# A change to a kernel

A Trainium2 kernel in raw Bass. Each change is traced through the code before it is run; then its result is given, and at the end why.

## The inputs

From the reference program:

~~~python
kernel_name = 'mk_gnn_ffn_d2_gnn_r8_ddf2d8'
~~~

The reference program's inputs, by name, type and shape:

~~~text
x: float32 [1250, 512]
src: int32 [21250]
dst: int32 [21250]
L0_gnn_Wl0: float32 [512, 512]
L0_gnn_bl0: float32 [512]
L0_gnn_Wr0: float32 [512, 512]
L0_gnn_Wl1: float32 [512, 512]
L0_gnn_bl1: float32 [512]
L0_gnn_Wr1: float32 [512, 512]
L0_ffn_w_q: float32 [512, 512]
L0_ffn_keys: float32 [8, 256, 2, 32]
L0_ffn_weight_down_embed: float32 [8192, 512]
L0_ffn_weight_up_embed: float32 [8192, 512]
L1_gnn_W1: float32 [512, 512]
L1_gnn_b1: float32 [512]
L1_gnn_W2: float32 [512, 512]
L1_gnn_b2: float32 [512]
L1_ffn_r_w1: float32 [512, 128]
L1_ffn_r_b1: float32 [128]
L1_ffn_r_w2: float32 [128, 3]
L1_ffn_r_b2: float32 [3]
L1_ffn_wq0: float32 [512, 512]
L1_ffn_wk0: float32 [512, 512]
L1_ffn_wv0: float32 [512, 512]
L1_ffn_wo0: float32 [512, 512]
L1_ffn_wq1: float32 [512, 512]
L1_ffn_wk1: float32 [512, 256]
L1_ffn_wv1: float32 [512, 256]
L1_ffn_wo1: float32 [512, 512]
L1_ffn_wq2: float32 [512, 512]
L1_ffn_wk2: float32 [512, 64]
L1_ffn_wv2: float32 [512, 64]
L1_ffn_wo2: float32 [512, 512]
~~~

## The kernel

This version passes the check below. Parts that the changes do not touch are left out, as marked.

~~~python
from contextlib import ExitStack
import concourse.bass as bass
from concourse import mybir
FP32 = mybir.dt.float32
BF16 = mybir.dt.bfloat16
FP16 = mybir.dt.float16
I32 = mybir.dt.int32
U32 = mybir.dt.uint32
ALU = mybir.AluOpType
ACT = mybir.ActivationFunctionType
X = mybir.AxisListType.X
NODES, D = 1250, 512
ROWS = 125
TILES = NODES // ROWS
FC = D // 128
EDGES = 21250
EROWS = 125
PER = 5
GROUPS = EDGES // (EROWS * PER)
WIN = 46
SLOTS = TILES + 1
WINDOWS = -(-NODES // WIN)
ADJ_W = NODES + WIN
OH_W = NODES + 3
HEADS, DKEY, KEYS, TOPK = 8, 32, 256, 16
GRID = TOPK * TOPK
DHEAD = 64
LN_EPS = 1e-5
BN_SCALE = float(1.0 / (1.0 + 1e-5) ** 0.5)
REPLACED = -3.0e38
TAKEN = -1.0e38
FREE = 1
GELU_A, GELU_C = 0.044715, 0.7978845608028654
KV_OPTS = (8, 4, 1)
SC = [(0, 512), (512, 1024), (1024, NODES)]
TB = [(0, 4), (4, 8), (8, TILES)]
def build(nc, a, out):
    ctx = ExitStack()
    with ctx:
        def sb(name, shape, dt=FP32):
            return ctx.enter_context(nc.sbuf_tensor(name, shape, dt))
        def sem(name):
            return ctx.enter_context(nc.semaphore(name))
        ds = bass.ds
# ... lines 45 to 47 left out
        xs = sb("xs", [128, TILES, D])
        wA = sb("wA", [128, FC, D])
        wB = sb("wB", [128, FC, D])
        wC = sb("wC", [128, FC, D])
        wD = sb("wD", [128, FC, D])
        wdT = sb("wdT", [128, FC, GRID])
        wu = sb("wu", [128, 2, D])
        sim = sb("sim", [128, HEADS, KEYS])
        grid = sb("grid", [128, HEADS, GRID])
        left = sb("left", [128, HEADS, GRID])
        row = sb("row", [128, D])
        colA = sb("colA", [128, FC, ROWS])
        colB = sb("colB", [128, FC, ROWS])
# ... lines 61 to 93 left out
        nmax = sb("nmax", [128, HEADS])
        psum_p = sb("psum_p", [128, HEADS])
        rinv = sb("rinv", [128, HEADS])
        ps = ctx.enter_context(nc.psum_tensor("ps", [128, 8, 512], FP32))
        xsf = xs[:, :, :].rearrange("p t n -> p (t n)")
        EG = EROWS * PER
# ... lines 100 to 119 left out
        def words(t):
            return t[:, :, :].rearrange("p a b -> p (a b)")
# ... lines 122 to 126 left out
        adjf = adj[:, :, :].rearrange("p a b -> p (a b)")
        vals = adjf[:, 0:TILES * D].rearrange("p (t n) -> p t n", n=D)
        probs = [adjf[0:ROWS, 5120 + 1250 * i:6370 + 1250 * i] for i in range(2)]
        probT = [adjf[0:ROWS, 7620 + 1250 * i:8870 + 1250 * i].rearrange("p (t n) -> p t n", n=ROWS) for i in range(2)]
        attn = adjf[0:ROWS, 10120:10632]
        outs = adjf[0:ROWS, 10632:11144]
        regAf = regA[:, :, :].rearrange("p t n -> p (t n)")
        keyT = regAf[:, 0:FC * NODES].rearrange("p (c n) -> p c n", n=NODES)
        x4T = regBf[:, 0:FC * NODES].rearrange("p (c n) -> p c n", n=NODES)
        rw1 = wdT[:, :, 0:128]
        def cols(bank):
            return ps[:, bank, 0:FC * ROWS].rearrange("p (c n) -> p c n", n=ROWS)
        psAgg, psTr, psQ = cols(0), cols(1), cols(3)
        psOut = ps[0:ROWS, 2, :]
# ... lines 141 to 146 left out
        def psS(i, c):
            return ps[0:ROWS, 3 * i + c, 0:SC[c][1] - SC[c][0]]
        def psSall(i):
            return ps[0:ROWS, 3 * i:3 * i + 3, :].rearrange("p a b -> p (a b)")[:, 0:NODES]
        psPT = ps[0:ROWS, 6, :]
        psPV = ps[0:ROWS, 7, :]
# ... lines 153 to 224 left out
        n_aggT = sem("n_aggT")
# ... lines 226 to 228 left out
        x3_done = sem("x3_done")
# ... lines 230 to 232 left out
        x4_tr = sem("x4_tr")
        x4_trT = sem("x4_trT")
# ... lines 235 to 242 left out
        kv_arrived = sem("kv_arrived")
        kv_ready = sem("kv_ready")
        qo_arrived = sem("qo_arrived")
        qo_ready = sem("qo_ready")
        k_cols = sem("k_cols")
        k_k = sem("k_k")
        k_kS = sem("k_kS")
        k_v = sem("k_v")
        k_vS = sem("k_vS")
        a_cols = sem("a_cols")
        a_q = sem("a_q")
        a_qT = sem("a_qT")
        a_s = sem("a_s")
        a_max = sem("a_max")
        a_exp = sem("a_exp")
        a_pt = sem("a_pt")
        a_ptS = sem("a_ptS")
        a_ptS2 = sem("a_ptS2")
        a_pv = sem("a_pv")
        a_dve = sem("a_dve")
        a_norm = sem("a_norm")
        a_otr = sem("a_otr")
        a_oT = sem("a_oT")
        a_o = sem("a_o")
        a_out = sem("a_out")
        stored = sem("stored")
        out_free = sem("out_free")
        FREED = (
# ... lines 271 to 273 left out
            n_aggT, x3_done, x4_tr, x4_trT, k_kS, k_v, k_vS, a_pt, a_ptS, a_ptS2,
            a_exp, a_o, a_out, out_free)
        block = ctx.enter_context(nc.Block())
        def w_view(ap):
            return ap.rearrange("(f p) n -> p f n", p=128)
        @block.sync
        def _(sp):
            sp.dma_start(src_i, a["src"].rearrange("(g e) -> g e", e=EG)).then_inc(edges_in, 16)
            sp.dma_start(dst_i, a["dst"].rearrange("(g e) -> g e", e=EG)).then_inc(edges_in, 16)
            sp.dma_start(regA[0:ROWS, :, :], a["x"].rearrange("(t p) n -> p t n", p=ROWS)).then_inc(x_in, 16)
            for freed in FREED:
                sp.sem_inc(freed, FREE)
            sp.dma_start(wA[:, :, :], w_view(a["Wl0T"])).then_inc(sage0_in, 16)
            sp.dma_start(wB[:, :, :], w_view(a["Wr0T"])).then_inc(sage0_in, 16)
            for i, n in enumerate(("bl0", "bl1", "b2")):
                sp.dma_start(biases[32 * i:32 * i + 1, :], a[n].rearrange("(o n) -> o n", o=1)).then_inc(bias_in, 16)
            sp.dma_start(wC[:, :, :], w_view(a["Wl1T"])).then_inc(sage1_in, 16)
            sp.dma_start(wD[:, :, :], w_view(a["Wr1T"])).then_inc(sage1_in, 16)
            sp.dma_start(wdT[:, :, :], w_view(a["wdT"][:, 0:GRID])).then_inc(expert_in, 16)
            sp.dma_start(wu[:, :, :], a["wu"][0:GRID, :].rearrange("(e p) n -> p e n", p=128)).then_inc(expert_in, 16)
            sp.dma_start(b1c[:, :], a["b1c"]).then_inc(b1_in, 16)
            sp.dma_start(rb1[:, :], a["rb1"].rearrange("(p o) -> p o", o=1)).then_inc(b1_in, 16)
            sp.dma_start(rw2[:, :], a["rw2"]).then_inc(b1_in, 16)
            sp.dma_start(rb2[:, :], a["rb2"].rearrange("(o n) -> o n", o=1)).then_inc(b1_in, 16)
            sp.wait_ge(s0_dense, TILES + FREE)
            sp.dma_start(wA[:, :, :], w_view(a["wq"])).then_inc(peer_in, 16)
            sp.wait_ge(keys_zero, 1)
            for h in range(HEADS):
                b = h % 4
                sp.dma_start(keyb[32 * b:32 * b + 32, h // 4, KEYS * b:KEYS * b + KEYS],
                             a["keysT"][0, h]).then_inc(peer_in, 16)
            with sp.Fori(0, TILES) as t:
                sp.wait_ge(x1_norm, t + FREE)
                sp.dma_start(xres[0:ROWS, :], a["x"].rearrange("(t p) n -> p t n", p=ROWS)[:, ds(t, 1), :]
                             ).then_inc(x_again, 16)
            sp.wait_ge(s1_dense, TILES + FREE)
            sp.dma_start(wC[:, :, :], w_view(a["W1"])).then_inc(gin_in, 16)
            sp.dma_start(wD[:, :, :], w_view(a["W2"])).then_inc(gin_in, 16)
            sp.wait_ge(f_hid, TILES + FREE)
            sp.dma_start(rw1, w_view(a["rw1"])).then_inc(router_in, 16)
            sp.wait_ge(r_sel, 1)
            sel = sp.value_load(seli[0:1, 0:1], min_val=0, max_val=2)
            for i, n_kv in enumerate(KV_OPTS):
                reps = HEADS // n_kv
                with sp.If(sel == i):
                    for w, n in ((wA, "wk"), (wB, "wv")):
                        for f in range(FC):
                            for r in range(reps):
                                dst = w[:, f, :].rearrange("p (k r d) -> p k r d", r=reps, d=DHEAD)[:, :, r, :]
                                sp.dma_start(dst, w_view(a[f"{n}{i}"])[:, f, :].rearrange("p (k d) -> p k d", d=DHEAD)
                                             ).then_inc(kv_arrived, 16)
                    sp.wait_ge(n_dense, TILES)
                    sp.dma_start(wC[:, :, :], w_view(a[f"wq{i}"])).then_inc(qo_arrived, 16)
                    sp.dma_start(wD[:, :, :], w_view(a[f"wo{i}"])).then_inc(qo_arrived, 16)
                    sp.wait_ge(kv_arrived, 16 * 2 * reps * FC)
            sp.sem_inc(kv_ready, 1)
            sp.wait_ge(qo_arrived, 32)
            sp.sem_inc(qo_ready, 1)
            with sp.Fori(0, TILES) as t:
                sp.wait_ge(a_out, t + 1 + FREE)
                sp.dma_start(out.rearrange("(t p) n -> p t n", p=ROWS)[:, ds(t, 1), :], outs).then_inc(stored, 16)
                sp.wait_ge(stored, 16 * t + 16)
                sp.sem_inc(out_free, 1)
            sp.wait_ge(stored, 16 * TILES)
        @block.gpsimd
        def _(g):
            nc.gpsimd.memset(ident[:, :], 0.0).then_inc(consts_set, 1)
            nc.gpsimd.memset(nhalf[:, :], -0.5).then_inc(consts_set, 1)
            nc.gpsimd.memset(ones_b[:, :], 1.0).then_inc(consts_set, 1)
            nc.gpsimd.memset(ones_r[:, :], 1.0).then_inc(consts_set, 1)
            g.wait_ge(consts_set, 4)
            nc.gpsimd.affine_select(out=ident[:, :], in_=ident[:, :], compare_op=ALU.not_equal, fill=1.0, base=0,
# ... lines 346 to 348 left out
            nc.gpsimd.iota(iota_w, pattern=[[1, WIN]], base=0, channel_multiplier=0,
                           allow_small_or_imprecise_dtypes=True).then_inc(iotas_set, 1)
            nc.gpsimd.memset(adjf, 0.0).then_inc(adj_zero, 1)
            def inv_std(n, dve_sem, dve_at, sem_out, b):
                g.wait_ge(dve_sem, dve_at)
                g.nop(nofuse=True)
                nc.gpsimd.tensor_scalar(rstd[0:ROWS, b:b + 1], mv[0:ROWS, b, 1:2], LN_EPS, None, ALU.add
                                        ).then_inc(sem_out, 1)
                g.wait_ge(sem_out, n + 1)
                nc.gpsimd.tensor_tensor(rstd[0:ROWS, b:b + 1], rstd[0:ROWS, b:b + 1], nhalf[0:ROWS, 0:1], ALU.pow
                                        ).then_inc(sem_out, 1)
# ... lines 360 to 413 left out
            def coefficients(t):
                g.wait_ge(b_pS, t + 1 + FREE)
                g.wait_ge(g_done, t + 1 + FREE)
                nc.gpsimd.tensor_tensor(coef[:, :], coef[:, :], gelu[:, :], ALU.mult).then_inc(b_coef, 1)
            def residual2(t):
                g.wait_ge(b_upS, t + 1 + FREE)
                nc.gpsimd.tensor_tensor(xs[0:ROWS, ds(t, 1), :], xs[0:ROWS, ds(t, 1), :], ups[0:ROWS, :].unsqueeze(1),
                                        ALU.add).then_inc(x2_done, 1)
# ... lines 422 to 452 left out
            with g.Fori(0, TILES) as t:
                g.wait_ge(x4_trT, TILES + FREE)
                g.wait_ge(k_v, t + FREE)
                g.nop(nofuse=True)
                nc.gpsimd.tensor_copy(colB[:, :, :], x4T[:, :, ds(t * ROWS, ROWS)]).then_inc(k_cols, 1)
            g.wait_ge(k_v, TILES + FREE)
            with g.Fori(0, TILES) as t:
                g.wait_ge(a_o, t + FREE)
                g.nop(nofuse=True)
                nc.gpsimd.tensor_copy(colB[:, :, :], x4T[:, :, ds(t * ROWS, ROWS)]).then_inc(a_cols, 1)
        @block.scalar
        def _(act):
            with act.Fori(0, TILES) as t:
                act.wait_ge(s0_tr, t + 1 + FREE)
                act.wait_ge(s0_dense, t + FREE)
                nc.scalar.copy(colB[:, :, :], psTr).then_inc(s0_trT, 1)
                act.wait_ge(s0_dense, t + 1 + FREE)
                nc.scalar.activation(regB[0:ROWS, ds(t, 1), :], psOut.unsqueeze(1), ACT.Relu).then_inc(s0_out, 1)
            def rows_T(t):
                act.wait_ge(s1_tr, t + 1)
                act.wait_ge(f_q, t + FREE)
                nc.scalar.copy(colB[:, :, :], psTr).then_inc(s1_trT, 1)
            def front(t):
                act.wait_ge(f_tr, t + 1 + FREE)
# ... lines 477 to 528 left out
            def x4_T(t):
                act.wait_ge(x4_tr, t + 1 + FREE)
                nc.scalar.copy(x4T[:, :, ds(t * ROWS, ROWS)], psTr).then_inc(x4_trT, 1)
# ... lines 532 to 544 left out
            act.wait_ge(r_hid, 1)
            nc.scalar.activation(hidr[:, :], psE[:, 0:1], ACT.Relu, bias=rb1[:, 0:1]).then_inc(r_hidS, 1)
            act.wait_ge(r_dve, 2)
            nc.scalar.activation(rt[0:1, 8:11], rt[0:1, 0:3], ACT.Exp, bias=rt[0:1, 4:5],
                                 accum_out=rt[0:1, 12:13]).then_inc(r_exp, 1)
            with act.Fori(0, TILES) as t:
                act.wait_ge(k_k, t + 1)
                nc.scalar.copy(keyT[:, :, ds(t * ROWS, ROWS)], psQ).then_inc(k_kS, 1)
            with act.Fori(0, TILES) as t:
                act.wait_ge(a_q, t + 1)
                nc.scalar.mul(colA[:, :, :], cols(6), DHEAD ** -0.5).then_inc(a_qT, 1)
                for h in range(HEADS):
                    if h >= 1:
                        act.wait_ge(a_pt, 3 * HEADS * t + 3 * h + FREE)
                        nc.scalar.copy(probT[(h - 1) % 2][:, 8:10, :],
                                       psPT[:, 0:2 * ROWS].rearrange("p (t n) -> p t n", n=ROWS)).then_inc(a_ptS2, 1)
                    act.wait_ge(a_max, HEADS * t + h + 1)
                    nc.scalar.activation(probs[h % 2], psSall(h % 2), ACT.Exp, bias=nmax[0:ROWS, h:h + 1],
                                         accum_out=psum_p[0:ROWS, h:h + 1]).then_inc(a_exp, 1)
                act.wait_ge(a_pt, 3 * HEADS * (t + 1) + FREE)
                nc.scalar.copy(probT[(HEADS - 1) % 2][:, 8:10, :],
                               psPT[:, 0:2 * ROWS].rearrange("p (t n) -> p t n", n=ROWS)).then_inc(a_ptS2, 1)
                act.wait_ge(a_otr, t + 1)
                nc.scalar.copy(colB[:, :, :], cols(6)).then_inc(a_oT, 1)
        @block.vector
        def _(v):
# ... lines 571 to 575 left out
            v.wait_ge(edge_dve, 3)
            nc.vector.tensor_scalar(rel_f, dst_f, bm[:, 0:1], None, ALU.subtract).then_inc(edge_dve, 1)
            v.wait_ge(edge_dve, 4)
            nc.vector.tensor_reduce(bm[:, 1:2], rel_f, X, ALU.max).then_inc(edge_dve, 1)
            v.wait_ge(edge_cols, 1)
            nc.vector.tensor_copy(src_c.rearrange("p g j -> p j g"),
# ... lines 582 to 674 left out
            def mean_T2(t):
                v.wait_ge(f_hid, t + FREE)
                mean_T(t, s1_agg, s1_dense, s1_aggT)
# ... lines 678 to 799 left out
            v.wait_ge(r_dve, 1)
            nc.vector.tensor_reduce(rt[0:1, 4:5], rt[0:1, 0:3], X, ALU.max, negate=True).then_inc(r_dve, 1)
            v.wait_ge(r_exp, 1)
            nc.vector.reciprocal(rt[0:1, 13:14], rt[0:1, 12:13]).then_inc(r_dve, 1)
            v.wait_ge(r_dve, 3)
            nc.vector.tensor_scalar(rt[0:1, 16:19], rt[0:1, 8:11], rt[0:1, 13:14], None, ALU.mult).then_inc(r_dve, 1)
            v.wait_ge(r_dve, 4)
            nc.vector.tensor_reduce(rt[0:1, 20:21], rt[0:1, 16:19], X, ALU.max).then_inc(r_dve, 1)
            v.wait_ge(r_dve, 5)
            nc.vector.tensor_scalar(rt[0:1, 24:27], rt[0:1, 16:19], rt[0:1, 20:21], None, ALU.is_lt).then_inc(r_dve, 1)
            v.wait_ge(r_dve, 6)
            nc.vector.tensor_scalar(rt[0:1, 28:29], rt[0:1, 25:26], 1.0, None, ALU.add).then_inc(r_dve, 1)
            v.wait_ge(r_dve, 7)
            nc.vector.tensor_tensor(seli[0:1, 0:1], rt[0:1, 28:29], rt[0:1, 24:25], ALU.mult).then_inc(r_sel, 1)
            with v.Fori(0, TILES) as t:
                v.wait_ge(k_v, t + 1 + FREE)
                nc.vector.tensor_copy(vals[0:ROWS, ds(t, 1), :], psOut.unsqueeze(1)).then_inc(k_vS, 1)
            def probs_T(t, h, c):
                lo, hi = TB[c]
                v.wait_ge(a_pt, 3 * HEADS * t + 3 * h + c + 1 + FREE)
                nc.vector.tensor_copy(probT[h % 2][:, lo:hi, :],
                                      psPT[:, 0:(hi - lo) * ROWS].rearrange("p (t n) -> p t n", n=ROWS)
                                      ).then_inc(a_ptS, 1)
            with v.Fori(0, TILES) as t:
                for h in range(HEADS):
                    if h >= 1:
                        probs_T(t, h - 1, 0)
                        probs_T(t, h - 1, 1)
                    v.wait_ge(a_s, HEADS * t + h + 1)
                    v.wait_ge(a_exp, HEADS * t + FREE)
                    nc.vector.tensor_reduce(nmax[0:ROWS, h:h + 1], psSall(h % 2), X, ALU.max, negate=True
                                            ).then_inc(a_max, 1)
                probs_T(t, HEADS - 1, 0)
                probs_T(t, HEADS - 1, 1)
                v.wait_ge(a_exp, HEADS * t + HEADS + FREE)
                nc.vector.reciprocal(rinv[0:ROWS, :], psum_p[0:ROWS, :]).then_inc(a_dve, 1)
                v.wait_ge(a_dve, t + 1)
                v.wait_ge(a_pv, HEADS * (t + 1))
                nc.vector.tensor_tensor(attn.rearrange("p (h d) -> p h d", d=DHEAD), psPV.rearrange("p (h d) -> p h d", d=DHEAD),
                                        rinv[0:ROWS, :].unsqueeze(2).broadcast_to([ROWS, HEADS, DHEAD]),
                                        ALU.mult).then_inc(a_norm, 1)
                v.wait_ge(a_o, t + 1 + FREE)
                v.wait_ge(out_free, t + FREE)
                nc.vector.tensor_tensor(outs.unsqueeze(1), ps[0:ROWS, 7, :].unsqueeze(1), xs[0:ROWS, ds(t, 1), :], ALU.add
                                        ).then_inc(a_out, 1)
        @block.tensor
        def _(pe):
# ... lines 847 to 855 left out
            tr(psE[0:1, 2 * PER * GROUPS:(2 * PER + 1) * GROUPS], bm[:, 0:1], idg)
            tr(psE[0:1, (2 * PER + 1) * GROUPS:(2 * PER + 2) * GROUPS], bm[:, 1:2], idg).then_inc(edge_cols, 1)
            def count(b, ohs):
                for t in range(TILES):
# ... lines 860 to 885 left out
            def transpose4(o, x):
                for f in range(FC):
                    last = tr(o[:, f, :], x[:, 128 * f:128 * f + 128], idr)
                return last
            def to_rows(o, lhs, w, start=True, stop=True):
                for f in range(FC):
                    last = mm(o, lhs[:, f, :], w[:, f, :], start=start and f == 0, stop=stop and f == FC - 1)
                return last
            def to_cols(o, w, rhs):
                for c in range(o.shape[1]):
                    for f in range(FC):
                        last = mm(o[:, c, :], w[:, f, 128 * c:128 * c + 128], rhs[:, f, :],
                                  start=f == 0, stop=f == FC - 1)
                return last
            def bias(o, i, stop):
                return mm(o, ones_r[32 * i:32 * i + 1, :], biases[32 * i:32 * i + 1, :], start=False, stop=stop)
# ... lines 902 to 970 left out
            def gin(t):
                pe.wait_ge(n_aggT, t + FREE)
                aggregate(t, regA).then_inc(n_agg, 1)
# ... lines 974 to 1000 left out
            pe.wait_ge(r_hidS, 1)
            mm(psE[0:1, 4:7], hidr[:, :], rw2[:, :], start=True, stop=True).then_inc(r_logit, 1)
            pe.wait_ge(kv_ready, 1)
            with pe.Fori(0, TILES) as t:
                pe.wait_ge(k_cols, t + 1)
                pe.wait_ge(k_kS, t + FREE)
                to_cols(psQ, wA, colB).then_inc(k_k, 1)
                pe.wait_ge(k_vS, t + FREE)
                to_rows(psOut, colB, wB).then_inc(k_v, 1)
            pe.wait_ge(qo_ready, 1)
            pe.wait_ge(k_kS, TILES + FREE)
            pe.wait_ge(k_vS, TILES + FREE)
            def score(t, h, c):
                r = slice(64 * (h % 2), 64 * (h % 2) + 64)
                if c == 0 and h >= 2:
                    pe.wait_ge(a_exp, HEADS * t + h - 1 + FREE)
                last = mm(psS(h % 2, c), colA[r, h // 2, :], keyT[r, h // 2, SC[c][0]:SC[c][1]], start=True, stop=True)
                if c == 2:
                    last.then_inc(a_s, 1)
            def prob_tr(t, h, c):
                lo, hi = TB[c]
                pe.wait_ge(a_exp, HEADS * t + h + 1 + FREE)
                if c == 0:
                    pe.wait_ge(a_ptS2, HEADS * t + h + FREE)
                else:
                    pe.wait_ge(a_ptS, 2 * HEADS * t + 2 * h + c + FREE)
                for k in range(lo, hi):
                    last = tr(psPT[:, ROWS * (k - lo):ROWS * (k - lo + 1)], probs[h % 2][:, ROWS * k:ROWS * (k + 1)], idr)
                last.then_inc(a_pt, 1)
            def prob_v(t, h):
                pe.wait_ge(a_ptS, 2 * HEADS * t + 2 * h + 2 + FREE)
                pe.wait_ge(a_ptS2, HEADS * t + h + 1 + FREE)
                for k in range(TILES):
                    last = mm(psPV[:, DHEAD * h:DHEAD * (h + 1)], probT[h % 2][:, k, :],
                              vals[0:ROWS, k, DHEAD * h:DHEAD * (h + 1)], start=k == 0, stop=k == TILES - 1)
                last.then_inc(a_pv, 1)
            with pe.Fori(0, TILES) as t:
                pe.wait_ge(a_cols, t + 1)
                pe.wait_ge(a_out, t + FREE)
                to_cols(cols(6), wC, colB).then_inc(a_q, 1)
                pe.wait_ge(a_qT, t + 1)
                for c in range(3):
                    score(t, 0, c)
                for h in range(HEADS):
                    for c in range(3):
                        if h + 1 < HEADS:
                            score(t, h + 1, c)
                        prob_tr(t, h, c)
                    if h >= 1:
                        prob_v(t, h - 1)
                prob_v(t, HEADS - 1)
                pe.wait_ge(a_norm, t + 1)
                transpose4(cols(6), attn).then_inc(a_otr, 1)
                pe.wait_ge(a_oT, t + 1)
                to_rows(ps[0:ROWS, 7, :], colB, wD).then_inc(a_o, 1)
def kernel(x, src, dst, L0_gnn_Wl0, L0_gnn_bl0, L0_gnn_Wr0, L0_gnn_Wl1, L0_gnn_bl1, L0_gnn_Wr1, L0_ffn_w_q,
# ... lines 1057 to 1073 left out
    for name, value in given.items():
        v = np.ascontiguousarray(value)
        arrays[f"in_{name}"] = v
        aps[name] = nc.dram_tensor(f"in_{name}", v.shape, mybir.dt.from_np(v.dtype), kind="ExternalInput").ap()
    out = nc.dram_tensor("out_x", (NODES, D), FP32, kind="ExternalOutput").ap()
# ... lines 1079 to 1082 left out
~~~

## The check

Each version is built for the chip and then run in the instruction-level simulator with its race detector on. The run must end, and the outputs must be finite and agree with the reference within bounds. A version can fail by a data race, a semaphore race, a deadlock, NaN or inf, wrong values, a read of memory that it has not written, or a refusal by the build. The simulator fills memory that was never written with NaN and refuses most reads of bytes that still belong to an earlier tile.

## Change 1, to the kernel above

~~~diff
--- before.py
+++ after.py
@@ -32,7 +32,8 @@
 FREE = 1
 GELU_A, GELU_C = 0.044715, 0.7978845608028654
 KV_OPTS = (8, 4, 1)
-SC = [(0, 512), (512, 1024), (1024, NODES)]
+SC = [[(0, 512), (512, 1024), (1024, NODES)], [(286, 798), (798, NODES), (0, 286)]]
+OWN = [(0, 1024), (286, NODES)]
 TB = [(0, 4), (4, 8), (8, TILES)]
 def build(nc, a, out):
     ctx = ExitStack()
@@ -52,9 +53,10 @@
         wD = sb("wD", [128, FC, D])
         wdT = sb("wdT", [128, FC, GRID])
         wu = sb("wu", [128, 2, D])
-        sim = sb("sim", [128, HEADS, KEYS])
-        grid = sb("grid", [128, HEADS, GRID])
-        left = sb("left", [128, HEADS, GRID])
+        work = sb("work", [128, 3, HEADS, KEYS])
+        sim = work[:, 0, :, :]
+        grid = work[:, 1, :, :]
+        left = work[:, 2, :, :]
         row = sb("row", [128, D])
         colA = sb("colA", [128, FC, ROWS])
         colB = sb("colB", [128, FC, ROWS])
@@ -92,7 +94,8 @@
         basei = sb("basei", [1, GROUPS], I32)
         flagi = sb("flagi", [1, 2], I32)
         nmax = sb("nmax", [128, HEADS])
-        psum_p = sb("psum_p", [128, HEADS])
+        psum_p = sb("psum_p", [128, 2, HEADS])
+        psums = sb("psums", [128, HEADS])
         rinv = sb("rinv", [128, HEADS])
         ps = ctx.enter_context(nc.psum_tensor("ps", [128, 8, 512], FP32))
         xsf = xs[:, :, :].rearrange("p t n -> p (t n)")
@@ -118,20 +121,25 @@
             "p (b j w) -> p b j w", b=2, j=PER)
         iota_n = regBf[0:EROWS, 3500:3500 + 640].bitcast(FP16)[:, 0:OH_W]
         def words(t):
-            return t[:, :, :].rearrange("p a b -> p (a b)")
+            return t.rearrange("p a b -> p (a b)")
         oh_src = [[oh_src0[:, j, :] for j in range(PER)],
                   [words((sim, sim, grid, grid, left)[j])[0:EROWS, 640 * (j % 2):640 * (j % 2) + 640].bitcast(BF16)[:, 0:OH_W]
                    for j in range(PER)]]
         rdeg = adj[:, TILES, 0:NODES]
         keyb = wB[:, :, :].rearrange("p a b -> p (a b)").rearrange("p (c n) -> p c n", c=2)
         adjf = adj[:, :, :].rearrange("p a b -> p (a b)")
-        vals = adjf[:, 0:TILES * D].rearrange("p (t n) -> p t n", n=D)
-        probs = [adjf[0:ROWS, 5120 + 1250 * i:6370 + 1250 * i] for i in range(2)]
-        probT = [adjf[0:ROWS, 7620 + 1250 * i:8870 + 1250 * i].rearrange("p (t n) -> p t n", n=ROWS) for i in range(2)]
-        attn = adjf[0:ROWS, 10120:10632]
-        outs = adjf[0:ROWS, 10632:11144]
+        key_h = adjf[:, 0:5000].bitcast(FP16).rearrange("p (h n) -> p h n", n=NODES)
+        key_l = adjf[:, 5000:10000].bitcast(FP16).rearrange("p (h n) -> p h n", n=NODES)
+        probs = [adjf[0:ROWS, 10000 + 1250 * i:11250 + 1250 * i] for i in range(2)]
+        cross = adjf[:, 10000:12500].bitcast(FP16).rearrange("p (c n) -> p c n", n=NODES)
+        attn = adjf[0:ROWS, 12500:13012]
+        outs = adjf[0:ROWS, 13012:13524]
+        vals = work[:, :, :, :].rearrange("p a b c -> p (a b c)")[0:ROWS, 0:TILES * D].bitcast(FP16).rearrange(
+            "p (t s n) -> p t s n", s=2, n=D)
+        probT = [w[0:ROWS, :, :].rearrange("p a b -> p (a b)")[:, 0:1250].bitcast(FP16).rearrange(
+            "p (s t n) -> p s t n", s=2, n=ROWS) for w in (wA, wB)]
         regAf = regA[:, :, :].rearrange("p t n -> p (t n)")
-        keyT = regAf[:, 0:FC * NODES].rearrange("p (c n) -> p c n", n=NODES)
+        query = regAf[:, 0:5000].bitcast(FP16).rearrange("p (h n) -> p h n", n=NODES)
         x4T = regBf[:, 0:FC * NODES].rearrange("p (c n) -> p c n", n=NODES)
         rw1 = wdT[:, :, 0:128]
         def cols(bank):
@@ -144,11 +152,10 @@
         psUp = ps[0:ROWS, 7, :]
         psAdj = [ps[:, i, 0:SLOTS * WIN].rearrange("p (s w) -> p s w", w=WIN) for i in range(2)]
         psE = ps[:, 2, :]
-        def psS(i, c):
-            return ps[0:ROWS, 3 * i + c, 0:SC[c][1] - SC[c][0]]
-        def psSall(i):
-            return ps[0:ROWS, 3 * i:3 * i + 3, :].rearrange("p a b -> p (a b)")[:, 0:NODES]
-        psPT = ps[0:ROWS, 6, :]
+        psf = ps[0:ROWS, :, :].rearrange("p a b -> p (a b)")
+        def psScore(i):
+            return psf[:, NODES * i:NODES * (i + 1)]
+        psTP = [ps[0:ROWS, 5 + i, :] for i in range(2)]
         psPV = ps[0:ROWS, 7, :]
         x_in = sem("x_in")
         edges_in = sem("edges_in")
@@ -246,34 +253,64 @@
         qo_ready = sem("qo_ready")
         k_cols = sem("k_cols")
         k_k = sem("k_k")
-        k_kS = sem("k_kS")
+        k_high = sem("k_high")
+        k_low = sem("k_low")
+        k_q = sem("k_q")
+        q_high = sem("q_high")
+        q_low = sem("q_low")
         k_v = sem("k_v")
-        k_vS = sem("k_vS")
-        a_cols = sem("a_cols")
-        a_q = sem("a_q")
-        a_qT = sem("a_qT")
-        a_s = sem("a_s")
+        v_high = sem("v_high")
+        v_low = sem("v_low")
+        crossed = sem("crossed")
+        a_score = sem("a_score")
         a_max = sem("a_max")
         a_exp = sem("a_exp")
-        a_pt = sem("a_pt")
-        a_ptS = sem("a_ptS")
-        a_ptS2 = sem("a_ptS2")
+        a_tr = sem("a_tr")
+        tr_act = sem("tr_act")
+        tr_dve = sem("tr_dve")
         a_pv = sem("a_pv")
-        a_dve = sem("a_dve")
+        a_inv = sem("a_inv")
         a_norm = sem("a_norm")
-        a_otr = sem("a_otr")
-        a_oT = sem("a_oT")
-        a_o = sem("a_o")
-        a_out = sem("a_out")
         stored = sem("stored")
         out_free = sem("out_free")
         FREED = (
             adj_added, s0_aggT, s0_tr, s0_trT, s0_dense, s0_out, s1_aggT, s1_dense,
             x1_norm, f_tr, f_trT, f_q, f_qT, f_simS, f_hid, f_hidT, p_top, p_grid,
             p_exp, p_weight, p_diag, b_p, b_pS, b_up, b_upS, g_done, x2_done,
-            n_aggT, x3_done, x4_tr, x4_trT, k_kS, k_v, k_vS, a_pt, a_ptS, a_ptS2,
-            a_exp, a_o, a_out, out_free)
+            n_aggT, x3_done, x4_tr, x4_trT, k_high, k_low, q_high, q_low, k_v, v_high, v_low,
+            tr_dve, out_free)
         block = ctx.enter_context(nc.Block())
+        def turns(t, h):
+            out_ = ["probs"] * 3 if (h >= 2 or not first(t)) and (not last_(t) or h < 2) else []
+            if not first(t) and h == 3:
+                out_ = out_ + ["attnT"]
+            if not first(t) and h == 4:
+                out_ = out_ + ["out"]
+            return out_
+        def first(t):
+            return isinstance(t, int) and t == 0
+        def last_(t):
+            return isinstance(t, int) and t == TILES
+        def turn(t, h, n):
+            kinds = [k for h_ in range(HEADS) for k in turns(1, h_)]
+            if first(t):
+                at, base = sum(len(turns(0, h_)) for h_ in range(h)) + n, 0
+                kinds = ["probs"] * (3 * HEADS - 6)
+                act = dve = max(at - 1, 0)
+                return at, at, act, dve
+            at = sum(len(turns(1, h_)) for h_ in range(h)) + n
+            if last_(t):
+                at = sum(len(turns(TILES, h_)) for h_ in range(h)) + n
+                kinds = [k for h_ in range(HEADS) for k in turns(TILES, h_)]
+            seq = ["probs", "probs"] + kinds
+            act = sum(k != "out" for k in seq[:at + 1]) - 2
+            dve = sum(k != "attnT" for k in seq[:at + 1]) - 2
+            n0, a0 = 3 * HEADS - 6, 3 * HEADS - 6
+            return at, n0 + (t - 1) * (3 * HEADS + 2) + at, a0 + (t - 1) * (3 * HEADS + 1) + act, \
+                a0 + (t - 1) * (3 * HEADS + 1) + dve
+        def OUT_DVE(t):
+            seq = [k for h_ in range(5) for k in turns(TILES if last_(t + 1) else 1, h_)]
+            return 3 * HEADS - 6 + t * (3 * HEADS + 1) + sum(k != "attnT" for k in seq)
         def w_view(ap):
             return ap.rearrange("(f p) n -> p f n", p=128)
         @block.sync
@@ -318,22 +355,38 @@
                 with sp.If(sel == i):
                     for w, n in ((wA, "wk"), (wB, "wv")):
                         for f in range(FC):
-                            for r in range(reps):
-                                dst = w[:, f, :].rearrange("p (k r d) -> p k r d", r=reps, d=DHEAD)[:, :, r, :]
-                                sp.dma_start(dst, w_view(a[f"{n}{i}"])[:, f, :].rearrange("p (k d) -> p k d", d=DHEAD)
-                                             ).then_inc(kv_arrived, 16)
+                            dst = w[:, f, :].rearrange("p (k r d) -> p k r d", r=reps, d=DHEAD)
+                            rows_ = w_view(a[f"{n}{i}"])[:, f, :].rearrange("p (k d) -> p k d", d=DHEAD)
+                            sp.dma_start(dst, rows_.unsqueeze(2).broadcast_to([128, n_kv, reps, DHEAD])
+                                         ).then_inc(kv_arrived, 16)
                     sp.wait_ge(n_dense, TILES)
                     sp.dma_start(wC[:, :, :], w_view(a[f"wq{i}"])).then_inc(qo_arrived, 16)
                     sp.dma_start(wD[:, :, :], w_view(a[f"wo{i}"])).then_inc(qo_arrived, 16)
-                    sp.wait_ge(kv_arrived, 16 * 2 * reps * FC)
+            sp.wait_ge(kv_arrived, 16 * 2 * FC)
             sp.sem_inc(kv_ready, 1)
             sp.wait_ge(qo_arrived, 32)
             sp.sem_inc(qo_ready, 1)
-            with sp.Fori(0, TILES) as t:
-                sp.wait_ge(a_out, t + 1 + FREE)
+            for part in range(2):
+                n = TILES // 2 * (part + 1)
+                at = slice(NODES // 2 * part, NODES // 2 * (part + 1))
+                sp.wait_ge(k_high, n + FREE)
+                sp.wait_ge(k_low, n + FREE)
+                for k in (key_h, key_l):
+                    kk = k.rearrange("p (c e) n -> p e c n", e=2)
+                    sp.dma_start(kk[64:128, 0, :, at], kk[0:64, 0, :, at]).then_inc(crossed, 16)
+                    sp.dma_start(kk[0:64, 1, :, at], kk[64:128, 1, :, at]).then_inc(crossed, 16)
+                sp.wait_ge(q_high, n + FREE)
+                sp.wait_ge(q_low, n + FREE)
+                qq = query.rearrange("p (c e) n -> p e c n", e=2)
+                sp.dma_start(qq[64:128, 0, :, at], cross[0:64, :, at]).then_inc(crossed, 16)
+                sp.dma_start(qq[0:64, 1, :, at], cross[64:128, :, at]).then_inc(crossed, 16)
+            with sp.Fori(0, TILES - 1) as t:
+                sp.wait_ge(tr_dve, OUT_DVE(t) + FREE)
                 sp.dma_start(out.rearrange("(t p) n -> p t n", p=ROWS)[:, ds(t, 1), :], outs).then_inc(stored, 16)
                 sp.wait_ge(stored, 16 * t + 16)
                 sp.sem_inc(out_free, 1)
+            sp.wait_ge(tr_dve, OUT_DVE(TILES - 1) + FREE)
+            sp.dma_start(out[NODES - ROWS:NODES, :], outs).then_inc(stored, 16)
             sp.wait_ge(stored, 16 * TILES)
         @block.gpsimd
         def _(g):
@@ -450,16 +503,11 @@
                     inv_std(4 * u + 2 * b, ln3_dve, 4 * u + 2 * (b + 1), ln3_rstd, b)
             with g.Fori(0, TILES) as t:
                 inv_std(2 * t, x4_dve, 2 * t + 2, x4_rstd, 0)
+            g.wait_ge(x4_trT, TILES + FREE)
             with g.Fori(0, TILES) as t:
-                g.wait_ge(x4_trT, TILES + FREE)
                 g.wait_ge(k_v, t + FREE)
                 g.nop(nofuse=True)
                 nc.gpsimd.tensor_copy(colB[:, :, :], x4T[:, :, ds(t * ROWS, ROWS)]).then_inc(k_cols, 1)
-            g.wait_ge(k_v, TILES + FREE)
-            with g.Fori(0, TILES) as t:
-                g.wait_ge(a_o, t + FREE)
-                g.nop(nofuse=True)
-                nc.gpsimd.tensor_copy(colB[:, :, :], x4T[:, :, ds(t * ROWS, ROWS)]).then_inc(a_cols, 1)
         @block.scalar
         def _(act):
             with act.Fori(0, TILES) as t:
@@ -547,25 +595,61 @@
             act.wait_ge(r_dve, 2)
             nc.scalar.activation(rt[0:1, 8:11], rt[0:1, 0:3], ACT.Exp, bias=rt[0:1, 4:5],
                                  accum_out=rt[0:1, 12:13]).then_inc(r_exp, 1)
+            kk = key_h.rearrange("p (c e) n -> p e c n", e=2)
+            qq = query.rearrange("p (c e) n -> p e c n", e=2)
             with act.Fori(0, TILES) as t:
+                at = ds(t * ROWS, ROWS)
                 act.wait_ge(k_k, t + 1)
-                nc.scalar.copy(keyT[:, :, ds(t * ROWS, ROWS)], psQ).then_inc(k_kS, 1)
-            with act.Fori(0, TILES) as t:
-                act.wait_ge(a_q, t + 1)
-                nc.scalar.mul(colA[:, :, :], cols(6), DHEAD ** -0.5).then_inc(a_qT, 1)
+                nc.scalar.copy(kk[0:64, 0, :, at], psQ[0:64, :, :])
+                nc.scalar.copy(kk[64:128, 1, :, at], psQ[64:128, :, :]).then_inc(k_high, 1)
+                act.wait_ge(k_q, t + 1)
+                nc.scalar.mul(qq[0:64, 0, :, at], psTr[0:64, :, :], DHEAD ** -0.5)
+                nc.scalar.mul(cross[64:128, :, at], psTr[64:128, :, :], DHEAD ** -0.5).then_inc(q_high, 1)
+                act.wait_ge(k_v, t + 1 + FREE)
+                nc.scalar.copy(vals[:, ds(t, 1), 0, :], psOut.unsqueeze(1)).then_inc(v_high, 1)
+            def exp_head(t, h):
+                n = HEADS * t + h
+                act.wait_ge(a_max, n + 1)
+                if h == 0 and not first(t):
+                    act.wait_ge(a_inv, 2 * t - 1)
+                for i, (lo, hi) in enumerate((SC[h % 2][2], OWN[h % 2])):
+                    nc.scalar.activation(probs[h % 2][:, lo:hi], psScore(h % 2)[:, lo:hi], ACT.Exp,
+                                         bias=nmax[0:ROWS, h:h + 1], accum_out=psum_p[0:ROWS, i, h:h + 1]
+                                         ).then_inc(a_exp, 1)
+            def act_turn(t, h, n, kind):
+                _, number, *_ = turn(t, h, n)
+                if kind == "out":
+                    return
+                act.wait_ge(a_tr, number + 1)
+                bank = turn(t, h, n)[0] % 2
+                if kind == "attnT":
+                    nc.scalar.copy(colB[:, :, :], cols(5 + bank)).then_inc(tr_act, 1)
+                    return
+                lo, hi = TB[n]
+                if n == 0:
+                    i = HEADS * t + h - 2
+                    if not (first(t) and h < 4):
+                        act.wait_ge(a_pv, i - 1)
+                nc.scalar.copy(probT[h % 2][:, 0, lo:hi, :],
+                               psTP[bank][:, 0:(hi - lo) * ROWS].rearrange("p (t n) -> p t n", n=ROWS)
+                               ).then_inc(tr_act, 1)
+            def act_step(t, h):
+                kinds = turns(t, h)
+                if kinds:
+                    act_turn(t, h, 0, kinds[0])
+                if not first(t) and h == 0:
+                    exp_head(t - 1, HEADS - 1)
+                elif h >= 1 and not last_(t):
+                    exp_head(t, h - 1)
+                for n in range(1, len(kinds)):
+                    act_turn(t, h, n, kinds[n])
+            for h in range(HEADS):
+                act_step(0, h)
+            with act.Fori(1, TILES) as t:
                 for h in range(HEADS):
-                    if h >= 1:
-                        act.wait_ge(a_pt, 3 * HEADS * t + 3 * h + FREE)
-                        nc.scalar.copy(probT[(h - 1) % 2][:, 8:10, :],
-                                       psPT[:, 0:2 * ROWS].rearrange("p (t n) -> p t n", n=ROWS)).then_inc(a_ptS2, 1)
-                    act.wait_ge(a_max, HEADS * t + h + 1)
-                    nc.scalar.activation(probs[h % 2], psSall(h % 2), ACT.Exp, bias=nmax[0:ROWS, h:h + 1],
-                                         accum_out=psum_p[0:ROWS, h:h + 1]).then_inc(a_exp, 1)
-                act.wait_ge(a_pt, 3 * HEADS * (t + 1) + FREE)
-                nc.scalar.copy(probT[(HEADS - 1) % 2][:, 8:10, :],
-                               psPT[:, 0:2 * ROWS].rearrange("p (t n) -> p t n", n=ROWS)).then_inc(a_ptS2, 1)
-                act.wait_ge(a_otr, t + 1)
-                nc.scalar.copy(colB[:, :, :], cols(6)).then_inc(a_oT, 1)
+                    act_step(t, h)
+            for h in range(HEADS):
+                act_step(TILES, h)
         @block.vector
         def _(v):
             v.wait_ge(edges_in, 32)
@@ -811,37 +895,80 @@
             nc.vector.tensor_scalar(rt[0:1, 28:29], rt[0:1, 25:26], 1.0, None, ALU.add).then_inc(r_dve, 1)
             v.wait_ge(r_dve, 7)
             nc.vector.tensor_tensor(seli[0:1, 0:1], rt[0:1, 28:29], rt[0:1, 24:25], ALU.mult).then_inc(r_sel, 1)
+            kl = key_l.rearrange("p (c e) n -> p e c n", e=2)
+            kk = key_h.rearrange("p (c e) n -> p e c n", e=2)
+            qq = query.rearrange("p (c e) n -> p e c n", e=2)
             with v.Fori(0, TILES) as t:
-                v.wait_ge(k_v, t + 1 + FREE)
-                nc.vector.tensor_copy(vals[0:ROWS, ds(t, 1), :], psOut.unsqueeze(1)).then_inc(k_vS, 1)
-            def probs_T(t, h, c):
-                lo, hi = TB[c]
-                v.wait_ge(a_pt, 3 * HEADS * t + 3 * h + c + 1 + FREE)
-                nc.vector.tensor_copy(probT[h % 2][:, lo:hi, :],
-                                      psPT[:, 0:(hi - lo) * ROWS].rearrange("p (t n) -> p t n", n=ROWS)
-                                      ).then_inc(a_ptS, 1)
-            with v.Fori(0, TILES) as t:
+                at = ds(t * ROWS, ROWS)
+                v.wait_ge(k_high, t + 1 + FREE)
+                nc.vector.tensor_tensor(kl[0:64, 0, :, at], psQ[0:64, :, :], kk[0:64, 0, :, at], ALU.subtract)
+                nc.vector.tensor_tensor(kl[64:128, 1, :, at], psQ[64:128, :, :], kk[64:128, 1, :, at], ALU.subtract
+                                        ).then_inc(k_low, 1)
+                v.wait_ge(q_high, t + 1 + FREE)
+                nc.vector.scalar_tensor_tensor(cross[0:64, :, at], psTr[0:64, :, :], DHEAD ** -0.5,
+                                               qq[0:64, 0, :, at], ALU.mult, ALU.subtract)
+                nc.vector.scalar_tensor_tensor(qq[64:128, 1, :, at], psTr[64:128, :, :], DHEAD ** -0.5,
+                                               cross[64:128, :, at], ALU.mult, ALU.subtract).then_inc(q_low, 1)
+                v.wait_ge(v_high, t + 1 + FREE)
+                nc.vector.tensor_tensor(vals[:, ds(t, 1), 1, :], psOut.unsqueeze(1), vals[:, ds(t, 1), 0, :],
+                                        ALU.subtract).then_inc(v_low, 1)
+            def max_head(t, h):
+                n = HEADS * t + h
+                v.wait_ge(a_score, n + 1)
+                if not first(t):
+                    v.wait_ge(a_exp, 2 * (HEADS * (t - 1) + h + 1))
+                nc.vector.tensor_reduce(nmax[0:ROWS, h:h + 1], psScore(h % 2), X, ALU.max, negate=True
+                                        ).then_inc(a_max, 1)
+            def dve_turn(t, h, n, kind):
+                place, number, act_n, _ = turn(t, h, n)
+                bank = place % 2
+                if kind == "attnT":
+                    return
+                if kind == "out":
+                    v.wait_ge(a_tr, number + 1)
+                    v.wait_ge(out_free, t - 1 + FREE)
+                    nc.vector.tensor_tensor(outs.unsqueeze(1), psTP[bank].unsqueeze(1), xs[0:ROWS, ds(t - 1, 1), :],
+                                            ALU.add).then_inc(tr_dve, 1)
+                    return
+                lo, hi = TB[n]
+                v.wait_ge(tr_act, taken_act(t, h, n) + 1)
+                nc.vector.tensor_tensor(probT[h % 2][:, 1, lo:hi, :],
+                                        psTP[bank][:, 0:(hi - lo) * ROWS].rearrange("p (t n) -> p t n", n=ROWS),
+                                        probT[h % 2][:, 0, lo:hi, :], ALU.subtract).then_inc(tr_dve, 1)
+            def taken_act(t, h, n):
+                if first(t):
+                    return turn(t, h, n)[0]
+                k = [x for h_ in range(h) for x in turns(t if last_(t) else 1, h_)] + turns(t if last_(t) else 1, h)[:n]
+                return 3 * HEADS - 6 + (t - 1) * (3 * HEADS + 1) + sum(x != "out" for x in k)
+            def dve_step(t, h):
+                kinds = turns(t, h)
+                if not first(t) and h == 0:
+                    max_head(t - 1, HEADS - 1)
+                elif h >= 1 and not last_(t):
+                    max_head(t, h - 1)
+                for n, kind in enumerate(kinds):
+                    dve_turn(t, h, n, kind)
+                if not first(t) and h == 0:
+                    v.wait_ge(a_exp, 2 * HEADS * t)
+                    nc.vector.tensor_tensor(psums[0:ROWS, :], psum_p[0:ROWS, 0, :], psum_p[0:ROWS, 1, :], ALU.add
+                                            ).then_inc(a_inv, 1)
+                if not first(t) and h == 1:
+                    v.wait_ge(a_inv, 2 * t - 1)
+                    nc.vector.reciprocal(rinv[0:ROWS, :], psums[0:ROWS, :]).then_inc(a_inv, 1)
+                if not first(t) and h == 2:
+                    v.wait_ge(a_inv, 2 * t)
+                    v.wait_ge(a_pv, HEADS * t)
+                    nc.vector.tensor_tensor(attn.rearrange("p (h d) -> p h d", d=DHEAD),
+                                            psPV.rearrange("p (h d) -> p h d", d=DHEAD),
+                                            rinv[0:ROWS, :].unsqueeze(2).broadcast_to([ROWS, HEADS, DHEAD]),
+                                            ALU.mult).then_inc(a_norm, 1)
+            for h in range(HEADS):
+                dve_step(0, h)
+            with v.Fori(1, TILES) as t:
                 for h in range(HEADS):
-                    if h >= 1:
-                        probs_T(t, h - 1, 0)
-                        probs_T(t, h - 1, 1)
-                    v.wait_ge(a_s, HEADS * t + h + 1)
-                    v.wait_ge(a_exp, HEADS * t + FREE)
-                    nc.vector.tensor_reduce(nmax[0:ROWS, h:h + 1], psSall(h % 2), X, ALU.max, negate=True
-                                            ).then_inc(a_max, 1)
-                probs_T(t, HEADS - 1, 0)
-                probs_T(t, HEADS - 1, 1)
-                v.wait_ge(a_exp, HEADS * t + HEADS + FREE)
-                nc.vector.reciprocal(rinv[0:ROWS, :], psum_p[0:ROWS, :]).then_inc(a_dve, 1)
-                v.wait_ge(a_dve, t + 1)
-                v.wait_ge(a_pv, HEADS * (t + 1))
-                nc.vector.tensor_tensor(attn.rearrange("p (h d) -> p h d", d=DHEAD), psPV.rearrange("p (h d) -> p h d", d=DHEAD),
-                                        rinv[0:ROWS, :].unsqueeze(2).broadcast_to([ROWS, HEADS, DHEAD]),
-                                        ALU.mult).then_inc(a_norm, 1)
-                v.wait_ge(a_o, t + 1 + FREE)
-                v.wait_ge(out_free, t + FREE)
-                nc.vector.tensor_tensor(outs.unsqueeze(1), ps[0:ROWS, 7, :].unsqueeze(1), xs[0:ROWS, ds(t, 1), :], ALU.add
-                                        ).then_inc(a_out, 1)
+                    dve_step(t, h)
+            for h in range(HEADS):
+                dve_step(TILES, h)
         @block.tensor
         def _(pe):
             mm, tr = nc.tensor.matmul, nc.tensor.transpose
@@ -1001,58 +1128,89 @@
             pe.wait_ge(r_hidS, 1)
             mm(psE[0:1, 4:7], hidr[:, :], rw2[:, :], start=True, stop=True).then_inc(r_logit, 1)
             pe.wait_ge(kv_ready, 1)
+            pe.wait_ge(qo_ready, 1)
             with pe.Fori(0, TILES) as t:
+                xt = x4T[:, :, ds(t * ROWS, ROWS)]
+                pe.wait_ge(k_low, t + FREE)
+                to_cols(psQ, wA, xt).then_inc(k_k, 1)
+                pe.wait_ge(q_low, t + FREE)
+                to_cols(psTr, wC, xt).then_inc(k_q, 1)
                 pe.wait_ge(k_cols, t + 1)
-                pe.wait_ge(k_kS, t + FREE)
-                to_cols(psQ, wA, colB).then_inc(k_k, 1)
-                pe.wait_ge(k_vS, t + FREE)
+                pe.wait_ge(v_low, t + FREE)
                 to_rows(psOut, colB, wB).then_inc(k_v, 1)
-            pe.wait_ge(qo_ready, 1)
-            pe.wait_ge(k_kS, TILES + FREE)
-            pe.wait_ge(k_vS, TILES + FREE)
+            pe.wait_ge(crossed, 16 * 12)
+            pe.wait_ge(v_low, TILES + FREE)
             def score(t, h, c):
-                r = slice(64 * (h % 2), 64 * (h % 2) + 64)
-                if c == 0 and h >= 2:
-                    pe.wait_ge(a_exp, HEADS * t + h - 1 + FREE)
-                last = mm(psS(h % 2, c), colA[r, h // 2, :], keyT[r, h // 2, SC[c][0]:SC[c][1]], start=True, stop=True)
+                if c == 0 and not (first(t) and h < 2):
+                    pe.wait_ge(a_exp, 2 * (HEADS * t + h - 1))
+                if c == 2 and not (first(t) and h < 1):
+                    pe.wait_ge(a_exp, 2 * (HEADS * t + h - 1) + 1)
+                lo, hi = SC[h % 2][c]
+                o = psScore(h % 2)[:, lo:hi]
+                q = query[:, h, ds(t * ROWS, ROWS)]
+                mm(o, q, key_h[:, h, lo:hi], start=True, stop=False)
+                last = mm(o, q, key_l[:, h, lo:hi], start=False, stop=True)
                 if c == 2:
-                    last.then_inc(a_s, 1)
-            def prob_tr(t, h, c):
-                lo, hi = TB[c]
-                pe.wait_ge(a_exp, HEADS * t + h + 1 + FREE)
-                if c == 0:
-                    pe.wait_ge(a_ptS2, HEADS * t + h + FREE)
+                    last.then_inc(a_score, 1)
+            def pe_turn(t, h, n, kind):
+                place, number, act_n, dve_n = turn(t, h, n)
+                bank = place % 2
+                if not (first(t) and place < 2):
+                    pe.wait_ge(tr_act, act_n)
+                    pe.wait_ge(tr_dve, dve_n + FREE)
+                if kind == "attnT":
+                    pe.wait_ge(a_norm, t)
+                    transpose4(cols(5 + bank), attn).then_inc(a_tr, 1)
+                elif kind == "out":
+                    pe.wait_ge(tr_act, attn_taken(t))
+                    to_rows(psTP[bank], colB, wD).then_inc(a_tr, 1)
                 else:
-                    pe.wait_ge(a_ptS, 2 * HEADS * t + 2 * h + c + FREE)
-                for k in range(lo, hi):
-                    last = tr(psPT[:, ROWS * (k - lo):ROWS * (k - lo + 1)], probs[h % 2][:, ROWS * k:ROWS * (k + 1)], idr)
-                last.then_inc(a_pt, 1)
-            def prob_v(t, h):
-                pe.wait_ge(a_ptS, 2 * HEADS * t + 2 * h + 2 + FREE)
-                pe.wait_ge(a_ptS2, HEADS * t + h + 1 + FREE)
+                    lo, hi = TB[n]
+                    if n == 0:
+                        pe.wait_ge(a_exp, 2 * (HEADS * t + h - 1))
+                    for k in range(lo, hi):
+                        last = tr(psTP[bank][:, ROWS * (k - lo):ROWS * (k - lo + 1)],
+                                  probs[h % 2][:, ROWS * k:ROWS * (k + 1)], idr)
+                    last.then_inc(a_tr, 1)
+            def attn_taken(t):
+                k = [x for h_ in range(4) for x in turns(t if last_(t) else 1, h_)]
+                return 3 * HEADS - 6 + (t - 1) * (3 * HEADS + 1) + sum(x != "out" for x in k)
+            def taken_by_dve(t, h):
+                if first(t):
+                    return sum(len(turns(0, h_)) for h_ in range(h + 1))
+                k = [x for h_ in range(h + 1) for x in turns(t if last_(t) else 1, h_)]
+                return 3 * HEADS - 6 + (t - 1) * (3 * HEADS + 1) + sum(x != "attnT" for x in k)
+            def prob_v(t, h, step_t, step_h):
+                pe.wait_ge(tr_dve, (taken_by_dve(step_t, step_h - 1) if step_h else taken_before(step_t)) + FREE)
+                if h == 0 and not first(t):
+                    pe.wait_ge(a_norm, t)
                 for k in range(TILES):
-                    last = mm(psPV[:, DHEAD * h:DHEAD * (h + 1)], probT[h % 2][:, k, :],
-                              vals[0:ROWS, k, DHEAD * h:DHEAD * (h + 1)], start=k == 0, stop=k == TILES - 1)
+                    for i in range(2):
+                        for j in range(2):
+                            last = mm(psPV[:, DHEAD * h:DHEAD * (h + 1)], probT[h % 2][:, i, k, :],
+                                      vals[:, k, j, DHEAD * h:DHEAD * (h + 1)],
+                                      start=k == i == j == 0, stop=k == TILES - 1 and i == j == 1)
                 last.then_inc(a_pv, 1)
-            with pe.Fori(0, TILES) as t:
-                pe.wait_ge(a_cols, t + 1)
-                pe.wait_ge(a_out, t + FREE)
-                to_cols(cols(6), wC, colB).then_inc(a_q, 1)
-                pe.wait_ge(a_qT, t + 1)
-                for c in range(3):
-                    score(t, 0, c)
+            def taken_before(t):
+                return 3 * HEADS - 6 + (t - 1) * (3 * HEADS + 1)
+            def pe_step(t, h):
+                kinds = turns(t, h)
+                for c in range(max(3, len(kinds))):
+                    if c < 3 and not last_(t):
+                        score(t, h, c)
+                    if c < len(kinds):
+                        pe_turn(t, h, c, kinds[c])
+                if h < 3 and not first(t):
+                    prob_v(t - 1, h + 5, t, h)
+                elif h >= 3 and not last_(t):
+                    prob_v(t, h - 3, t, h)
+            for h in range(HEADS):
+                pe_step(0, h)
+            with pe.Fori(1, TILES) as t:
                 for h in range(HEADS):
-                    for c in range(3):
-                        if h + 1 < HEADS:
-                            score(t, h + 1, c)
-                        prob_tr(t, h, c)
-                    if h >= 1:
-                        prob_v(t, h - 1)
-                prob_v(t, HEADS - 1)
-                pe.wait_ge(a_norm, t + 1)
-                transpose4(cols(6), attn).then_inc(a_otr, 1)
-                pe.wait_ge(a_oT, t + 1)
-                to_rows(ps[0:ROWS, 7, :], colB, wD).then_inc(a_o, 1)
+                    pe_step(t, h)
+            for h in range(HEADS):
+                pe_step(TILES, h)
 def kernel(x, src, dst, L0_gnn_Wl0, L0_gnn_bl0, L0_gnn_Wr0, L0_gnn_Wl1, L0_gnn_bl1, L0_gnn_Wr1, L0_ffn_w_q,
            L0_ffn_keys, L0_ffn_weight_down_embed, L0_ffn_weight_up_embed, L1_gnn_W1, L1_gnn_b1, L1_gnn_W2,
            L1_gnn_b2, L1_ffn_r_w1, L1_ffn_r_b1, L1_ffn_r_w2, L1_ffn_r_b2, L1_ffn_wq0, L1_ffn_wk0, L1_ffn_wv0,
~~~

### Trace

1. Hunks in order.
 - `SC` becomes per-parity and `OWN` is new. `sim`, `grid`, `left` become views of `work`. `psum_p` is doubled and `psums` added.
 - `adjf` is re-laid: `key_h`, `key_l`, `probs`/`cross`, `attn`, `outs`. `vals` sits on `work`, `probT` on `wA`/`wB`, `query` on `regA`.
 - `psScore` takes PSUM columns 0:2500, `psTP` banks 5 and 6, `psPV` stays in bank 7. Semaphores are renamed and `FREED` is changed.
 - `turns`, `turn` and `OUT_DVE` are new counting helpers.
 - SP: broadcast K/V loads, half-swapping DMAs on `crossed`, output stores.
 - Pool drops the `a_cols` loop. ACT, DVE and PE get new projection loops and a skewed pipeline with t=0 and t=10 peeled.

2. Layout. `adj` holds 11*1296 = 14256 words. The last view, `outs`, ends at 13524. It overlaps `rdeg` (12960 on), an earlier-phase operand. `query` needs 5000 of 5120 words, `vals` 5120 of 6144, and `probT` 1250 of 2048. The fp16 counts agree: 10000 = 8*1250, 10240 = 10*2*512, 2500 = 2*10*125. SBUF growth is 64 bytes per partition, and there is one semaphore fewer.

3. K/V loads. Each branch issues 2*4 = 8 DMAs, whatever `n_kv` is. `sp.wait_ge(kv_arrived, 16 * 2 * FC)` = 128 is therefore the full count. The repetition is on the source. The Trainium skill's DMA page forbids naming an element twice in the destination only, and `dst` names each element once.

4. Does PE read `x4T` before ACT has written it? `to_cols(psQ, wA, xt)` precedes `pe.wait_ge(k_cols, t + 1)`. PE first waits for `kv_ready`, which follows `r_sel`, which follows `r_exp`. That Exp stands after the `x4_T` copies on ACT's strict FIFO, so the chain covers the read.

5. Projection loop, t=0. PE writes bank 3 after `k_low` >= 1. ACT copies both halves and raises `k_high` to 2; DVE subtracts and raises `k_low` to 2. Bank 1 follows through `q_high`/`q_low`, bank 2 through `v_high`/`v_low`. At t=9 the waits are 10 and the end values 11. ACT is always finished with a bank before DVE reads it, and PE returns only after DVE. The first of each pair of ACT or DVE instructions carries no increment; the second one's increment stands behind it on a strict FIFO queue.

6. Content of the halves, with h = 2c+e.
 - For e=0, `qq[0:64, 0]` is high. DVE's `cross[0:64]` is low, and the DMA puts it in rows 64:128.
 - For e=1, ACT's `cross[64:128]` is high and is sent to rows 0:64; DVE writes the low part to `qq[64:128, 1]`.
 - `key_h` and `key_l` are each copied to the opposite half. Two matmuls over 128 rows thus give (qh+ql)(kh+kl).

 The DMAs move columns 0:625 after five tiles and 625:1250 after ten, while later tiles write other columns. There are 2*(4+2) = 12 DMAs, matched by `16 * 12`. `cross` shares bytes with `probs`, but the first exp follows a score that follows this wait.

7. Bank 2 is shared by both score buffers: 1250 is bank 2 column 226, and 1250+286 = 1536 starts bank 3. Can PE write bank 2 while ACT or DVE reads it? For head n, c=2 waits for `a_exp` >= 2(n-1)+1, which is the first exp of head n-1. ACT runs `SC[h % 2][2]`, the bank 2 part, first, and it follows that head's max. The other part, `OWN`, stays in banks 0-1 or 3-4. c=0 waits for 2(n-1), so head n-2 is entirely read. At t=0, h=1 the wait is 1, which head 0 supplies. A start flag clears bank 2's bits, but each score's start/stop pair is consecutive, so no open sum is lost.

8. Turn counts. t=0 has 18 turns, a middle tile 26, and t=10 has 8 (six probs, attnT, out). ACT takes 25 per middle tile, skipping out; DVE takes 25, skipping attnT. Both 18 and 26 are even, so bank parity carries over. For `at`=0, `seq[:1]` gives 1-2 = -1: at t=1 PE waits for `tr_act` >= 17, turn 16 of the first tile, the previous user of bank 5. For `at`=14 the ACT count is `kinds[:13]` = 13, including attnT at place 12. At t=10, attnT is place 6 and out is place 7. `attn_taken` counts 7 there and 13 in the middle, which is through attnT both times.

9. `probT` and `probs` reuse. ACT waits for `a_pv` >= i-1 before writing head i, so head i-2's product is done; DVE follows through `tr_act`. Head 0's product runs at step 3 after `taken_by_dve(0, 2)` = 9? That figure is wrong: t=0 has turns only from h=2, so the count is 3, exactly head 0's. For step 0, `taken_before(t)` = 18+25(t-1) ends with head 5 of the preceding tile. Exp of head h-1 overwrites head h-3's `probs`; the `a_tr` wait on turn 0 of step h comes after that head's transposes on PE.

10. Can the skew deadlock? At (t,0) PE issues scores 0 and 1 and turns 0 and 1, then needs the first exp of head 7. DVE does that head's max before its turns, and ACT needs only turn 0 before the exp. At step 2, `attn` waits for `a_pv` >= 8t, supplied by head 7's product, which needs DVE at most through its first turn of step 2, ahead of `attn`. PE's attnT at step 3 then waits for `a_norm` >= t. At t=1, `max_head(t-1, 7)` waits for 2*(8*(-1)+8) = 0, harmless.

11. Normalisation and store. `a_inv` rises by two per tile, and the waits 2t-1 and 2t match; `exp_head(t, 0)` waits for 2t-1 before reusing `psum_p`. `prob_v` of head 0 waits for `a_norm` >= t before touching bank 7. `OUT_DVE(t)` is 18+25t+16, and for t=9 it is 18+225+7; both equal the number of DVE turns before out, and +1 comes from FREE. At t=10, `out_free` >= 10 is met by 9 stores plus 1.

12. Operands. fp16 pairs with fp16 in both product matmuls, and the sums are fp32 in PSUM. DVE's subtracts take one PSUM input each, in equal partition ranges. `query[:, h, ds(...)]` is a stationary operand at a register offset; the Trainium skill does not say that this is barred. High plus low parts keep about 22 bits. Lines such as `gin` and `aggregate` are left out and could use an old name; nothing printed shows it.

13. No fault was found. The riskiest access is the shared bank 2 write, closed by `pe.wait_ge(a_exp, 2 * (HEADS * t + h - 1) + 1)`. What remains uncertain is the dynamic stationary operand and the unseen lines. The forecast is a pass.

Verdict before the run: it passes the check (chance of passing: 82 in 100).

### Result

The version passed the check.

## Why change 1 passed

A near version deadlocked:

~~~text
DeadlockException: Deadlock detected!
simulate(): machine quiescent with 5 timeline(s) still parked — deadlock:
  The program has branches, so an instruction said to be still to come may never run.
  Core 0: SP is stuck at I-4539 (FusedRegOps, just before kernel.py:385): tr_dve (Sem210) is 251 and must be >= 260. Everything found on this core that adds to it has run; SP I-93 (EventSemaphore, just before kernel.py:323) is the last in program order.
  Core 0: PL is stuck at I-4533 (EventSemaphore): barrier_Pool_Activation_PE_DVE_SP_gather (Sem96) is 3 and must be >= 4. SP I-4530 (Drain) would add 1, but comes 7 instructions after I-4539, where SP is stuck.
[cut]
~~~

From that version to this one:

~~~diff
--- before.py
+++ after.py
@@ -310,5 +310,5 @@
                 a0 + (t - 1) * (3 * HEADS + 1) + dve
         def OUT_DVE(t):
-            seq = [k for h_ in range(5) for k in turns(1, h_)]
+            seq = [k for h_ in range(5) for k in turns(TILES if last_(t + 1) else 1, h_)]
             return 3 * HEADS - 6 + t * (3 * HEADS + 1) + sum(k != "attnT" for k in seq)
         def w_view(ap):
@@ -381,9 +381,11 @@
                 sp.dma_start(qq[64:128, 0, :, at], cross[0:64, :, at]).then_inc(crossed, 16)
                 sp.dma_start(qq[0:64, 1, :, at], cross[64:128, :, at]).then_inc(crossed, 16)
-            with sp.Fori(0, TILES) as t:
+            with sp.Fori(0, TILES - 1) as t:
                 sp.wait_ge(tr_dve, OUT_DVE(t) + FREE)
                 sp.dma_start(out.rearrange("(t p) n -> p t n", p=ROWS)[:, ds(t, 1), :], outs).then_inc(stored, 16)
                 sp.wait_ge(stored, 16 * t + 16)
                 sp.sem_inc(out_free, 1)
+            sp.wait_ge(tr_dve, OUT_DVE(TILES - 1) + FREE)
+            sp.dma_start(out[NODES - ROWS:NODES, :], outs).then_inc(stored, 16)
             sp.wait_ge(stored, 16 * TILES)
         @block.gpsimd
~~~

The counts of `tr_dve` could most easily have broken in the last output store. DVE makes 18 increments in tile 0 and 25 in each of steps 1 to 9, so 243. In step 10 `turns` returns six "probs", "attnT" and "out", and DVE skips "attnT": 7 more, 250 in all. `FREE` adds one, and the final value is 251.

In the near version `OUT_DVE` always counted `turns(1, h_)`: 16 DVE turns through "out". At t=9 it gave 18+225+16 = 259, and SP waited for 260. The message reports exactly that: `tr_dve` is 251 "and must be >= 260", with everything that adds to it already run.

Here `turns(TILES if last_(t + 1) else 1, h_)` gives 7 for the last tile, so the wait is 18+225+7+1 = 251. `last_` needs a Python int, which this loop's `Fori` index is not. The loop is therefore cut to `sp.Fori(0, TILES - 1)`, and the last store is issued with `OUT_DVE(TILES - 1)`. Both hunks are needed.

The rule comes from the code and the message: a wait must not exceed the increments its semaphore will receive.

On a chip. No chip run of this version is shown, and a pass in the simulator leaves that open.

The trace in hindsight. The forecast was right. Step 11 decided it: it recounted `OUT_DVE` as 18+25t+16, and 18+225+7 for t=9, and matched both with the turns that DVE takes. Step 8's eight turns at t=10 supply the 7. Step 13 ranked the shared bank 2 write as riskiest; the near version's fault lay in the store count, which step 11 had already closed. One clause of step 11 is false: 16 and 7 are not the DVE turns "before out" in that step, which are 15 and 6, but the turns through "out" itself. Its totals stand, and the store needs "out" to be counted. Step 9 raises 9 as a question and corrects it to 3 itself. Step 4 rests partly on left-out lines, where `x4_T` is called. The pass settles, for the simulator, step 12's doubts about the register-offset stationary operand and unseen uses of old names.

To carry over. When a pipelined loop gets a shortened peeled last pass, recompute every semaphore target for that pass, and check that helpers choosing it by `isinstance(t, int)` are called with an int there, not with a loop register.
